# A change to a kernel

A Trainium2 kernel in raw Bass. Each change is traced through the code before it is run; then its result is given, and at the end why.

## The kernel

This version passes the check below. Parts that the changes do not touch are left out, as marked.

~~~python
from contextlib import ExitStack
import concourse.bass as bass
from concourse import mybir
F32 = mybir.dt.float32
I32 = mybir.dt.int32
ALU = mybir.AluOpType
ACT = mybir.ActivationFunctionType
AX = mybir.AxisListType
P = 128
BATCH, SEQ, DM = 32, 256, 128
TOK = BATCH * SEQ
DI = 256
NH = DI // P
NST = 16
L = 32
CH = SEQ // L
NC = BATCH * CH
NI = 32
TAPS = 4
BLK = 512
NBLK = TOK // BLK
BB = BLK // SEQ
CB = BLK // L
TB = BLK // P
NT = TOK // P
NE = 8
FF = 256
FH = FF // P
ROW = DM + 1
# ... lines 30 to 43 stand in the diff
        def sem(name):
            return ctx.enter_context(nc.semaphore(name))
        bank = [ctx.enter_context(nc.psum_tensor(f"bank{n}", [P, 512], F32)) for n in range(8)]
        u_reg = sb("u_reg", [P, NH * NI * NC])
# ... lines 48 to 54 stand in the diff
        leave = o_reg[:, :].rearrange("p (h i m) -> p h i m", h=NH, i=NI)
        z_rows = t_reg[:, :].rearrange("p (t w) -> p t w", w=ROW)
        hT = o_reg[:, :].rearrange("p (k n) -> p k n", n=BLK)
        xn = e_reg[:, :].rearrange("p (t d) -> p t d", d=DM)
# ... lines 59 to 61 left out
        acc = [[work[:, 3100 + 512 * (2 * r + h):3100 + 512 * (2 * r + h + 1)] for h in range(NH)]
               for r in range(3)]
# ... lines 64 to 72 stand in the diff
        small = sb("small", [P, 16 + 64 + 64])
        in_b_sb = small[:, 0:4]
# ... lines 75 to 80 left out
        gam = small[:, 112:113]
        bet = small[:, 113:114]
        tap_bias = small[:, 114:116]
        outb = sb("outb", [P, DM])
        ident = sb("ident", [P, P])
        decay = sb("decay", [P, NI])
        first_mask = sb("first_mask", [P, BATCH, CH])
        stats = [sb(f"stats{r}", [P, TB, 6]) for r in range(2)]
        mv = [sb(f"mv{r}", [P, TB, 2]) for r in range(2)]
        rs = [sb(f"rs{r}", [P, 6, TB]) for r in range(2)]
        half_neg = sb("half_neg", [P, TB])
        logits = sb("logits", [P, NE, NT])
        top_p = sb("top_p", [P, NT])
        slot = sb("slot", [P, NT], I32)
        tile_expert = sb("tile_expert", [P, SLOT_TILES], I32)
        sc = u_reg
# ... lines 97 to 104 left out
        pw_f = sc[:, 1280:2304].rearrange("p (h n t) -> p h n t", h=NH, n=NST)
        pw = sc[:, 256:2304]
# ... lines 107 to 118 stand in the diff
        w1T = u_reg[:, 2 * GW:3 * GW]
        w2T = u_reg[:, 3 * GW:4 * GW]
# ... lines 121 to 124 left out
        hs12 = u_reg[:, v0 + 32:v0 + 59]
# ... lines 126 to 155 stand in the diff
        def _(sp):
# ... lines 157 to 160 left out
            for k in range(NBLK):
                if k >= 2:
                    sp.wait_ge(S["a_mm"], k - 1)
                sp.dma_start(xT_sb[k % 2], xT[:, k * BLK:(k + 1) * BLK]).then_inc(S[f"xT_in{k % 2}"], 16)
# ... lines 165 to 175 stand in the diff
            sp.dma_start(n1[:, 0, :, :], sw1.rearrange("(h p) d -> p h d", p=P)).then_inc(S["w_in"], 16)
            for e in range(NE):
                sp.dma_start(n1[:, 1 + e, :, :], ew1[e].rearrange("(h p) d -> p h d", p=P)).then_inc(S["w_in"], 16)
# ... lines 179 to 206 stand in the diff
            pe.wait_ge(S["params_in"], 16 * NPAR)
# ... lines 208 to 250 left out
            def x2(k):
                pe.wait_ge(S[f"cT_in{k % 2}"], 16 * (k // 2 + 1))
                if k:
                    pe.wait_ge(S["c_gate"], NH * k)
                else:
                    pe.wait_ge(S["b_evac"], 2 * NI)
                for h in range(NH):
                    last = mm(bank[h][:, :], w_in[:, DI + h * P:DI + (h + 1) * P], xT_sb[k % 2], start=True, stop=True)
                last.then_inc(S["c_x2"], 1)
            def project(k):
                pe.wait_ge(S["c_mul"], NH * (k + 1))
                if k >= 2:
# ... lines 263 to 269 stand in the diff
                pe.wait_ge(S["c_z"], TB * (k + 1))
                if k >= 2:
                    pe.wait_ge(S["c_hT"], k - 1)
                for j in range(TB):
                    last = nc.tensor.transpose(bank[4 + k % 2][:, j * P:(j + 1) * P], z_rows[:, TB * k + j, 0:DM],
                                               ident[:, :])
                last.then_inc(S["c_zt"], 1)
            def route(k):
                pe.wait_ge(S["c_hT"], k + 1)
                if k:
                    pe.wait_ge(S["c_lg"], k)
                for j in range(TB):
                    last = mm(bank[6][:, NE * j:NE * (j + 1)], hT[:, k, j * P:(j + 1) * P], w_rt[:, :],
# ... lines 283 to 299 stand in the diff
            for g in range(9):
# ... lines 301 to 332 left out
            pe.wait_ge(S["r_dve"], R_LAST)
# ... lines 334 to 386 stand in the diff
            act.wait_ge(S["params_in"], 16 * NPAR)
            af(dt_, logdt, ACT.Exp).then_inc(S["tb_act"], 1)
# ... lines 389 to 402 stand in the diff
                    act.wait_ge(S["a_conv"], 6 * (k - 1))
                if k >= 3:
                    act.wait_ge(S["a_tr"], NH * (k - 2))
                for h in range(NH):
                    ps = bank[2 * (k % 2) + h][:, :]
                    af(x1p[k % 2][h][:, :, TAPS - 1:], ps.rearrange("p (b t) -> p b t", b=BB), ACT.Identity,
                       bias=in_b_sb[:, h:h + 1]).then_inc(S["a_evac"], 1)
                    af(acc[k % 3][h], ps, ACT.Identity, bias=tap_bias[:, h:h + 1],
                       scale=conv_w_sb[:, h, TAPS - 1:TAPS]).then_inc(S["a_evac"], 1)
# ... lines 412 to 417 stand in the diff
                act.wait_ge(S["a_conv"], 6 * (k + 1))
# ... lines 419 to 428 left out
            def gates(k):
                act.wait_ge(S["c_x2"], k + 1)
                if k >= 2:
                    act.wait_ge(S["c_mul"], NH * (k - 1))
                elif k == 0:
                    act.wait_ge(S["b_y"], NI)
                    act.wait_ge(S["fill_in"], 16 * (SLOT_TILES // FILL + 1))
                for h in range(NH):
                    af(gate[k % 2][h], bank[h][:, :], ACT.Silu, bias=in_b_sb[:, 2 + h:3 + h]).then_inc(S["c_gate"], 1)
# ... lines 438 to 449 stand in the diff
                act.wait_ge(S["w_t"], g + 1)
                both = u_reg[:, 2 * GW:4 * GW]
                af(both[:, 512 * g:512 * (g + 1)], bank[2 + g % 2][:, :], ACT.Copy).then_inc(S["w_c"], 1)
            for k in range(NBLK):
# ... lines 454 to 456 left out
                for h in range(FH):
                    af(h1[k % 2][h], bank[2 * (k % 2) + h][:, :], ACT.Silu).then_inc(S["s_act"], 1)
            def known(v):
# ... lines 460 to 483 stand in the diff
            n_tb = [0]
            def table(ins):
                ins.then_inc(S["tb_dve"], 1)
# ... lines 487 to 492 stand in the diff
            dtb = dt_.rearrange("p (h a) -> p h a", a=1).broadcast_to([P, NH, NST])
            table(v.tensor_tensor(a_, aexp, dtb, ALU.mult))
# ... lines 495 to 505 left out
            table(v.tensor_tensor(flat(pw_f), wide(a_), times(t_fwd), ALU.mult))
            dve.wait_ge(S["tb_act"], 3)
# ... lines 508 to 514 stand in the diff
            table(v.tensor_copy(dsrc.rearrange("p (h n) -> p h n", h=NH), pw_f[:, :, :, L - 1]))
            settled()
            for h in range(NH):
                table(v.tensor_reduce(kpad[:, h, 0:L], ksrc[:, h, :, :].rearrange("p n t -> p t n"), AX.X, ALU.add))
                table(v.transpose(etr[:, h, :, :].rearrange("p n i -> p (n i)"), esrc[:, h, :, :].rearrange("p n t -> p (n t)")))
                table(v.transpose(otr[:, h, :, :].rearrange("p t i -> p (t i)"), osrc[:, h, :, :].rearrange("p t s -> p (t s)")))
# ... lines 521 to 533 stand in the diff
                    v.tensor_copy(enter[rows, h, :, 32 * q + 16 * h:32 * q + 16 * h + 16],
                                  etr[rows, h, :, :].rearrange("p n i -> p i n")).then_inc(S["tb_place_dve"], 1)
# ... lines 536 to 545 left out
            def spread(k):
                dve.wait_ge(S["a_silu"], NH * (k + 1))
# ... lines 548 to 554 stand in the diff
            conv(0)
# ... lines 556 to 571 left out
            def gather(k):
# ... lines 573 to 590 stand in the diff
                if k >= 2:
                    dve.wait_ge(S["c_rs"], k - 1)
# ... lines 593 to 595 left out
            def normalise(k):
                dve.wait_ge(S["c_rs"], k + 1)
# ... lines 598 to 627 stand in the diff
            cnt = rsm[:, 128:136]
# ... lines 629 to 631 left out
            base = rsm[:, 160:168]
            w8 = rsm[:, 168:176]
# ... lines 634 to 639 stand in the diff
                return ap.rearrange("p (e a) -> p e a", a=1).broadcast_to([P, NE, NT])
# ... lines 641 to 667 left out
            r_step(v.tensor_tensor(rt[4], rt[4], over_t(base), ALU.add))
# ... lines 669 to 674 stand in the diff
            r_step(v.tensor_reduce(ef, ej, AX.X, ALU.add))
# ... lines 676 to 699 left out
            for k in range(NBLK):
                dve.wait_ge(S["s_dn"], k + 1)
                xv = xn[:, TB * k:TB * (k + 1), :]
                v.tensor_tensor(xv, bank[4 + k % 2][:, :].rearrange("p (j d) -> p j d", j=TB), xv,
# ... lines 704 to 757 stand in the diff
            g.dma_start(outb[:, :], out_b.rearrange("(a d) -> a d", a=1).broadcast_to([P, DM])).then_inc(S["fill_in"], 16)
            g.memset(work[:, 1024:3096], 0.0).then_inc(S["consts"], 1)
            g.iota(t_rev, pattern=[[-1, L]], base=L - 1, channel_multiplier=0,
                   allow_small_or_imprecise_dtypes=True).then_inc(S["consts"], 1)
            g.iota(t_fwd, pattern=[[1, L]], base=1, channel_multiplier=0,
                   allow_small_or_imprecise_dtypes=True).then_inc(S["consts"], 1)
            g.memset(ident[:, :], 0.0).then_inc(S["consts"], 1)
            g.memset(first_mask[:, :, :], 1.0).then_inc(S["consts"], 1)
            g.memset(half_neg[:, :], -0.5).then_inc(S["consts"], 1)
            pool.wait_ge(S["consts"], 6)
# ... lines 768 to 783 stand in the diff
                g.tensor_tensor(decay_row[r], first_mask[:, :, :].rearrange("p b c -> p (b c)"),
# ... lines 785 to 789 left out
            with pool.Fori(1, NI // 2) as j:
# ... lines 791 to 802 stand in the diff
            def multiply(k):
# ... lines 804 to 812 stand in the diff
            pool_chain = sem("pool_chain")
            def chain(ins):
                ins.then_inc(pool_chain, 1)
                n_p[0] += 1
                pool.wait_ge(pool_chain, n_p[0])
            def rstd(k):
# ... lines 819 to 823 left out
                chain(g.tensor_tensor(t[:, 1, :], t[:, 0, :], half_neg[:, :], ALU.pow))
# ... lines 825 to 836 stand in the diff
                rstd(k)
            pool.wait_ge(S["c_z"], TB * NBLK)
# ... lines 839 to 872 stand in the diff
    from concourse.bass_utils import run_bass_kernel_spmd as run
    a = {k: np.asarray(v) for k, v in inputs.items()}
    rows = np.ascontiguousarray(a["L0_attn_x"].reshape(TOK, DM))
# ... lines 876 to 894 left out
~~~

## The check

Each version is built for the chip and then run in the instruction-level simulator with its race detector on. The run must end, and the outputs must be finite and agree with the reference within bounds. A version can fail by a data race, a semaphore race, a deadlock, NaN or inf, wrong values, a read of memory that it has not written, or a refusal by the build. The simulator fills memory that was never written with NaN and refuses most reads of bytes that still belong to an earlier tile. The race detector takes semaphore waits and drains, with what follows from them, as order. Queue order serves between TensorE's matmuls and transposes, except in the row-tile case below; on another engine it does not order a compute instruction's write after an earlier compute instruction's read, whatever the distance. It also counts as data races, when nothing orders them, two engines on one PSUM bank and 32-partition quadrant, reads included; two matmuls from different row tiles of one tiling mode into one bank and quadrant; and two Pool instructions in which different Q7 cores both read or both write the same 16 partitions, the cores being counted from each operand's start partition. A wait on an engine's compute instruction covers its earlier compute instructions. Most reads of SBUF or PSUM bytes last written under another tensor's name are refused, padding included.

## Change 1, to the kernel above

~~~diff
--- before.py
+++ after.py
@@ -30,14 +30,16 @@
 SLOT_TILES = NT + NE
 PADW = SEQ + TAPS - 1
 EPS = 1e-5
+GRP = 8
 FILL = SLOT_TILES // 3
 def build(nc, xT, x, in_wT, in_b, conv_w, conv_b, a_log, b_par, c_par, log_dt, out_wT, out_b,
           sw1, sw2, ew1, ew2, routerT, gamma, beta, out):
     sorted_rows = nc.dram_tensor("sorted_rows", (SLOT_TILES * P, ROW), F32).ap()
     routed_out = nc.dram_tensor("routed_out", (TOK + SLOT_TILES * P, DM), F32).ap()
-    x_tiles = x.rearrange("(k j p) d -> k p j d", j=TB, p=P)
-    out_tiles = out.rearrange("(k j p) d -> k p j d", j=TB, p=P)
-    routed_tiles = routed_out[0:TOK, :].rearrange("(k j p) d -> k p j d", j=TB, p=P)
+    x_tiles = x.rearrange("(k p j) d -> k p j d", j=TB, p=P)
+    out_tiles = out.rearrange("(k p j) d -> k p j d", j=TB, p=P)
+    routed_tiles = routed_out[0:TOK, :].rearrange("(k p j) d -> k p j d", j=TB, p=P)
+    sorted_slots = sorted_rows.rearrange("(p j) w -> p j w", p=P)
     with ExitStack() as ctx:
         def sb(name, shape, dt=F32):
             return ctx.enter_context(nc.sbuf_tensor(name, shape, dt))
@@ -48,7 +50,7 @@
         t_reg = sb("t_reg", [P, NT * ROW])
         e_reg = sb("e_reg", [P, NH * NI * P])
         o_reg = sb("o_reg", [P, NH * NI * P])
-        work = sb("work", [P, 6272])
+        work = sb("work", [P, 7168])
         u_all = u_reg[:, :].rearrange("p (h i c) -> p h i c", h=NH, i=NI)
         toep = t_reg[:, 0:NH * NI * P].rearrange("p (h i m) -> p h i m", h=NH, i=NI)
         enter = e_reg[:, :].rearrange("p (h i m) -> p h i m", h=NH, i=NI)
@@ -64,9 +66,10 @@
         decay_row = [work[:, 1024 + 256 * r:1280 + 256 * r] for r in range(2)]
         states = [work[:, 1536 + 256 * r:1792 + 256 * r] for r in range(2)]
         gate = [[work[:, 1024 + 512 * (2 * r + h):1536 + 512 * (2 * r + h)] for h in range(NH)] for r in range(2)]
-        yT = [[work[:, 3072 + 512 * (2 * r + h):3584 + 512 * (2 * r + h)] for h in range(NH)] for r in range(2)]
-        x_in = [sb(f"x_in{r}", [P, TB, DM]) for r in range(2)]
-        res = [work[:, 5120 + 512 * r:5632 + 512 * r].rearrange("p (j d) -> p j d", j=TB) for r in range(2)]
+        yT = [[work[:, 3072 + 512 * (2 * r + h):3584 + 512 * (2 * r + h)] for h in range(NH)] for r in range(3)]
+        late = sb("late", [P, 2048])
+        x_in = [late[:, 512 * r:512 * r + 512].rearrange("p (j d) -> p j d", j=TB) for r in range(2)]
+        res = [work[:, 6144 + 512 * r:6656 + 512 * r].rearrange("p (j d) -> p j d", j=TB) for r in range(2)]
         w_in = sb("w_in", [P, 2 * DI])
         w_out = sb("w_out", [P, NH, DM])
         w_rt = sb("w_rt", [P, NE])
@@ -107,12 +110,12 @@
         esrc = sc[:, 2304:3328].rearrange("p (h n t) -> p h n t", h=NH, n=NST)
         ksrc = sc[:, 3328:4352].rearrange("p (h n t) -> p h n t", h=NH, n=NST)
         kpad = sc[:, 4352:4480].rearrange("p (h t) -> p h t", h=NH)
+        windows = [bass.AP(sc[:, :].tensor, 4352 + 64 * h, [[NH * NI * NC, P], [1, L], [1, L]]) for h in range(NH)]
         osrc = sc[:, 4480:6528].rearrange("p (h t s) -> p h t s", h=NH, s=32)
         dsrc = sc[:, 6528:6560]
         ttr = sc[:, 6592:8640].rearrange("p (h t i) -> p h t i", h=NH, i=NI)
         etr = sc[:, 8640:9664].rearrange("p (h n i) -> p h n i", h=NH, i=NI)
-        otr = sc[:, 9664:11712].rearrange("p (h t i) -> p h t i", h=NH, i=NI)
-        tsrc = sc[:, 11712:13760].rearrange("p (h t s) -> p h t s", h=NH, s=32)
+        otr = late[:, :].rearrange("p (h t i) -> p h t i", h=NH, i=NI)
         GW = (1 + NE) * FF
         nat1 = u_reg[:, 0:GW]
         nat2 = u_reg[:, GW:2 * GW]
@@ -126,30 +129,31 @@
         nhs12 = u_reg[:, v0 + 64:v0 + 91]
         s12 = u_reg[:, v0:v0 + 27]
         rt = [work[:, 512 * n:512 * (n + 1)].rearrange("p (e t) -> p e t", e=NE) for n in range(6)]
-        rsm = sb("rsm", [P, 640])
+        rsm = work[:, 4736:5376]
         lead_mask = work[:, 3072:3584].rearrange("p (e t) -> p e t", e=NE)
         tri = work[:, 3584:3712]
         ones = work[:, 3712:3840]
         h1 = [[u_reg[:, v0 + 128 + 512 * (2 * r + h):v0 + 640 + 512 * (2 * r + h)] for h in range(FH)] for r in range(2)]
-        zt = [sb(f"zt{r}", [P, ROW]) for r in range(4)]
-        hb = [work[:, 128 * r:128 * r + 128] for r in range(2)]
-        ab = [work[:, 256 + 256 * r:512 + 256 * r] for r in range(2)]
-        aT = [work[:, 768 + 256 * r:1024 + 256 * r] for r in range(2)]
-        yt = [work[:, 1280 + 128 * r:1408 + 128 * r] for r in range(4)]
-        yb = [work[:, 2048 + 512 * r:2560 + 512 * r].rearrange("p (j d) -> p j d", j=TB) for r in range(2)]
-        ob = [work[:, 3072 + 512 * r:3584 + 512 * r].rearrange("p (j d) -> p j d", j=TB) for r in range(2)]
+        zt = [z_rows[:, m, :] for m in range(GRP)]
+        ids = sb("ids", [P, GRP], I32)
+        hb = [work[:, 128 * r:128 * r + 128] for r in range(4)]
+        w1s = [work[:, 512 + 256 * r:768 + 256 * r] for r in range(4)]
+        ab = [work[:, 1536 + 256 * r:1792 + 256 * r] for r in range(4)]
+        yt = [work[:, 2560 + 128 * r:2688 + 128 * r] for r in range(GRP)]
+        yb = [work[:, 3584 + 512 * r:4096 + 512 * r].rearrange("p (j d) -> p j d", j=TB) for r in range(4)]
+        ob = [work[:, 5632 + 512 * r:6144 + 512 * r].rearrange("p (j d) -> p j d", j=TB) for r in range(3)]
         fill = work[:, 2048:2048 + FILL * ROW].rearrange("p (j w) -> p j w", w=ROW)
         S = {n: sem(n) for n in (
-            "params_in", "consts", "tb_act", "tb_dve", "tb_zero", "tb_place_act", "tb_place_dve", "tb_place_pool",
+            "params_in", "consts", "tb_act", "tb_dve", "tb_zero", "tb_zero_dve", "tb_place_act", "tb_place_dve", "tb_place_pool",
             "xT_in0", "xT_in1", "a_mm", "a_evac", "a_conv", "a_silu", "a_tr",
             "b_s", "b_y", "b_h", "b_d0", "b_evac",
             "x_in0s", "x_in1s", "cT_in0", "cT_in1", "c_x2", "c_gate", "c_ytr", "c_mul", "c_xb", "c_out", "c_r",
             "c_st", "c_ag", "c_rs", "c_xn", "c_z", "c_zt", "c_hT", "c_l", "c_lg",
             "r_dve", "r_exp", "r_pe", "r_cst", "fill_in", "unused", "scat",
             "w_in", "w_q", "w_t", "w_c", "s_up", "s_act", "s_dn", "s_add",
-            "d_in0", "d_in1", "d_in2", "d_in3", "d_t", "d_h", "d_up", "d_act", "d_t2", "d_at", "d_o", "d_y",
-            "d_sc0", "d_sc1", "d_sc2", "d_sc3",
-            "e_in0", "e_in1", "e_y", "e_st", "e_ag", "e_rs", "e_n", "e_out0", "e_out1")}
+            "d_in0", "d_in1", "d_t", "d_h", "d_w", "d_id", "d_up", "d_act", "d_o", "d_y",
+            *(f"d_sc{m}" for m in range(8)), "e_in0", "e_in1", "e_in2", "e_in3", "e_y", "e_st", "e_ag", "e_rs", "e_n",
+            "e_out0", "e_out1", "e_out2")}
         NPAR = 12
         block = ctx.enter_context(nc.Block())
         @block.sync
@@ -165,11 +169,12 @@
             for k in range(NBLK):
                 if k < 2:
                     sp.wait_ge(S["a_mm"], NBLK - 1 + k)
+                    sp.wait_ge(S["tb_place_pool"], 8)
                 else:
                     sp.wait_ge(S["c_x2"], k - 1)
                     sp.wait_ge(S["c_r"], k - 1)
                 sp.dma_start(xT_sb[k % 2], xT[:, k * BLK:(k + 1) * BLK]).then_inc(S[f"cT_in{k % 2}"], 16)
-                sp.dma_start(x_in[k % 2][:, :, :], x_tiles[k]).then_inc(S[f"x_in{k % 2}s"], 16)
+                sp.dma_start(x_in[k % 2], x_tiles[k]).then_inc(S[f"x_in{k % 2}s"], 16)
             sp.wait_ge(S["c_ytr"], NH * NBLK)
             n1 = nat1.rearrange("p (e h d) -> p e h d", h=FH, d=DM)
             n2 = nat2.rearrange("p (e f) -> p e f", f=FF)
@@ -179,28 +184,30 @@
             sp.dma_start(n2[:, 0, :], sw2).then_inc(S["w_in"], 16)
             sp.dma_start(n2[:, 1:, :], ew2.rearrange("e d f -> d e f")).then_inc(S["w_in"], 16)
             sp.wait_ge(S["scat"], 16 * NT)
-            def load(j, q, r):
+            def load(q, half):
                 if not (isinstance(q, int) and q == 0):
-                    sp.wait_ge(S[f"d_sc{r}"], 16 * q)
-                sp.dma_start(zt[r][:, :], sorted_rows[bass.ds(j * P, P), :]).then_inc(S[f"d_in{r}"], 16)
-            for r in range(4):
-                load(r, 0, r)
-            with sp.Fori(1, SLOT_TILES // 4) as q:
-                for r in range(4):
-                    load(q * 4 + r, q, r)
-            for r in range(4):
-                sp.wait_ge(S[f"d_sc{r}"], 16 * (SLOT_TILES // 4))
-            for k in range(NBLK + 1):
+                    sp.wait_ge(S["d_t"], q * GRP - 4 + 4 * half)
+                    sp.wait_ge(S["d_id"], q * 2 - 1 + half)
+                sp.dma_start(z_rows[:, 4 * half:4 * half + 4, :],
+                             sorted_slots[:, bass.ds(q * GRP + 4 * half, 4), :]).then_inc(S[f"d_in{half}"], 16)
+            load(0, 0)
+            load(0, 1)
+            with sp.Fori(1, SLOT_TILES // GRP) as q:
+                load(q, 0)
+                load(q, 1)
+            for m in range(GRP):
+                sp.wait_ge(S[f"d_sc{m}"], 16 * (SLOT_TILES // GRP))
+            for k in range(NBLK + 3):
                 if k < NBLK:
-                    if k >= 2:
-                        sp.wait_ge(S["e_n"], TB * (k - 1))
-                    sp.dma_start(yb[k % 2], routed_tiles[k]).then_inc(S[f"e_in{k % 2}"], 16)
-                if k >= 1:
-                    m = k - 1
+                    if k >= 4:
+                        sp.wait_ge(S["e_n"], TB * (k - 3))
+                    sp.dma_start(yb[k % 4], routed_tiles[k]).then_inc(S[f"e_in{k % 4}"], 16)
+                if k >= 3:
+                    m = k - 3
                     sp.wait_ge(S["e_n"], TB * (m + 1))
-                    sp.dma_start(out_tiles[m], ob[m % 2]).then_inc(S[f"e_out{m % 2}"], 16)
-            for r in range(2):
-                sp.wait_ge(S[f"e_out{r}"], 16 * (NBLK // 2))
+                    sp.dma_start(out_tiles[m], ob[m % 3]).then_inc(S[f"e_out{m % 3}"], 16)
+            for r in range(3):
+                sp.wait_ge(S[f"e_out{r}"], 16 * ((NBLK + 2 - r) // 3))
         @block.tensor
         def _(pe):
             mm = nc.tensor.matmul
@@ -263,7 +270,7 @@
                     pe.wait_ge(S["c_r"], k - 1)
                 for j in range(TB):
                     for h in range(NH):
-                        last = mm(bank[2 + k % 2][:, j * P:(j + 1) * P], yT[k % 2][h][:, j * P:(j + 1) * P],
+                        last = mm(bank[2 + k % 2][:, j * P:(j + 1) * P], yT[k % 3][h].rearrange("p (m j) -> p j m", j=TB)[:, j, :],
                                   w_out[:, h, :], start=(h == 0), stop=(h == NH - 1))
                 last.then_inc(S["c_out"], 1)
             def turn_z(k):
@@ -283,17 +290,18 @@
                               start=True, stop=True)
                 last.then_inc(S["c_l"], 1)
             x2(0)
-            for k in range(NBLK + 2):
-                if k + 1 < NBLK:
-                    x2(k + 1)
+            x2(1)
+            for k in range(NBLK + 3):
                 if k < NBLK:
                     project(k)
-                if 1 <= k <= NBLK:
-                    turn_z(k - 1)
-                if k >= 2:
-                    route(k - 2)
+                if k + 2 < NBLK:
+                    x2(k + 2)
+                if 2 <= k < NBLK + 2:
+                    turn_z(k - 2)
+                if k >= 3:
+                    route(k - 3)
             pe.wait_ge(S["r_dve"], 9)
-            pe.wait_ge(S["r_cst"], 5)
+            pe.wait_ge(S["r_cst"], 8)
             mm(bank[7][:, :], tri, rt[1].rearrange("p e t -> p (e t)"), start=True, stop=True)
             mm(bank[5][:, :], ones, rt[1].rearrange("p e t -> p (e t)"), start=True, stop=True).then_inc(S["r_pe"], 1)
             tv = tern[:, :]
@@ -334,53 +342,43 @@
             def known(v):
                 return isinstance(v, int)
             def turn(j, q, r):
-                pe.wait_ge(S[f"d_in{r}"], (q + 1) * 16)
+                pe.wait_ge(S[f"d_in{r // 4}"], (q + 1) * 16)
                 if not (known(j) and j < 2):
                     pe.wait_ge(S["d_h"], j - 1)
                 nc.tensor.transpose(bank[r % 2][:, 0:P], zt[r][:, 0:DM], ident[:, :]).then_inc(S["d_t"], 1)
             def expert_up(j, r):
-                e = pe.value_load(tile_expert[0:1, bass.ds(j, 1)], min_val=0, max_val=NE - 1)
                 pe.wait_ge(S["d_h"], j + 1)
+                pe.wait_ge(S["d_w"], j + 1)
                 if not (known(j) and j < 2):
                     pe.wait_ge(S["d_act"], j - 1)
-                mm(bank[2 + r % 2][:, 0:FF], hb[r % 2], w1T[:, bass.ds(e * FF + FF, FF)],
-                   start=True, stop=True).then_inc(S["d_up"], 1)
-            def turn_hidden(j, r):
-                pe.wait_ge(S["d_act"], j + 1)
-                if not (known(j) and j < 2):
-                    pe.wait_ge(S["d_at"], j - 1)
                 for h in range(FH):
-                    last = nc.tensor.transpose(bank[4 + r % 2][:, h * P:(h + 1) * P], ab[r % 2][:, h * P:(h + 1) * P],
-                                               ident[:, :])
-                last.then_inc(S["d_t2"], 1)
+                    last = mm(bank[2 + r % 2][:, h * P:(h + 1) * P], w1s[r % 4][:, h * P:(h + 1) * P], hb[r % 4],
+                              start=True, stop=True)
+                last.then_inc(S["d_up"], 1)
             def expert_down(j, r):
                 e = pe.value_load(tile_expert[0:1, bass.ds(j, 1)], min_val=0, max_val=NE - 1)
-                pe.wait_ge(S["d_at"], j + 1)
+                pe.wait_ge(S["d_act"], j + 1)
                 if not (known(j) and j < 2):
                     pe.wait_ge(S["d_y"], j - 1)
                 for h in range(FH):
-                    last = mm(bank[6 + r % 2][:, 0:DM], aT[r % 2][:, h * P:(h + 1) * P],
+                    last = mm(bank[4 + r % 2][:, 0:DM], ab[r % 4][:, h * P:(h + 1) * P],
                               w2T[:, bass.ds(e * FF + (FF + h * P), DM)], start=(h == 0), stop=(h == FH - 1))
                 last.then_inc(S["d_o"], 1)
             def pe_steps(j0, q, first=False):
-                for r in range(4):
+                for r in range(GRP):
                     turn(j0 + r, q, r)
-                    if not first or r >= 1:
-                        expert_up(j0 + r - 1, (r - 1) % 4)
                     if not first or r >= 2:
-                        turn_hidden(j0 + r - 2, (r - 2) % 4)
-                    if not first or r >= 3:
-                        expert_down(j0 + r - 3, (r - 3) % 4)
+                        expert_up(j0 + (r - 2), (r - 2) % GRP)
+                    if not first or r >= 4:
+                        expert_down(j0 + (r - 4), (r - 4) % GRP)
             pe_steps(0, 0, first=True)
-            with pe.Fori(1, SLOT_TILES // 4) as q:
-                pe_steps(q * 4, q)
+            with pe.Fori(1, SLOT_TILES // GRP) as q:
+                pe_steps(q * GRP, q)
             n = SLOT_TILES
-            expert_up(n - 1, 3)
-            turn_hidden(n - 2, 2)
-            expert_down(n - 3, 1)
-            turn_hidden(n - 1, 3)
-            expert_down(n - 2, 2)
-            expert_down(n - 1, 3)
+            for m in range(4):
+                if m < 2:
+                    expert_up(n - 2 + m, GRP - 2 + m)
+                expert_down(n - 4 + m, GRP - 4 + m)
         @block.scalar
         def _(act):
             af = nc.scalar.activation
@@ -389,14 +387,6 @@
             af(aexp, alog, ACT.Exp).then_inc(S["tb_act"], 1)
             act.wait_ge(S["tb_dve"], 6)
             af(pw, pw, ACT.Exp).then_inc(S["tb_act"], 1)
-            act.wait_ge(S["tb_zero"], 6)
-            act.wait_ge(S["tb_dve"], TB_TR)
-            for h in range(NH):
-                for q in range(4):
-                    rows = slice(32 * q, 32 * q + 32)
-                    af(toep[rows, h, :, 32 * q:32 * q + 32],
-                       ttr[rows, h, :, :].rearrange("p t i -> p i t")[:, :, ::-1],
-                       ACT.Copy).then_inc(S["tb_place_act"], 1)
             def evac(k):
                 act.wait_ge(S["a_mm"], k + 1)
                 if k >= 2:
@@ -412,6 +402,14 @@
             act.wait_ge(S["consts"], 8)
             act.wait_ge(S["tb_dve"], 7)
             evac(0)
+            act.wait_ge(S["tb_zero_dve"], 1)
+            act.wait_ge(S["tb_dve"], TB_TR)
+            for h in range(NH):
+                for q in range(4):
+                    rows = slice(32 * q, 32 * q + 32)
+                    af(toep[rows, h, :, 32 * q:32 * q + 32],
+                       ttr[rows, h, :, :].rearrange("p t i -> p i t")[:, :, ::-1],
+                       ACT.Copy).then_inc(S["tb_place_act"], 1)
             for k in range(NBLK):
                 if k + 1 < NBLK:
                     evac(k + 1)
@@ -438,12 +436,22 @@
             def norm_T(k):
                 act.wait_ge(S["c_zt"], k + 1)
                 af(hT[:, k, :], bank[4 + k % 2][:, :], ACT.Identity, bias=bet, scale=gam).then_inc(S["c_hT"], 1)
+            def ffn_norm(k):
+                act.wait_ge(S["c_xn"], TB * (k + 1))
+                if k == 0:
+                    act.wait_ge(S["r_cst"], 1)
+                for j in range(TB):
+                    af(z_rows[:, TB * k + j, 0:DM], xn[:, TB * k + j, :], ACT.Copy,
+                       scale=rs[k % 2][:, 4, j:j + 1]).then_inc(S["c_z"], 1)
             gates(0)
-            for k in range(NBLK + 1):
-                if k + 1 < NBLK:
-                    gates(k + 1)
-                if k >= 1:
-                    norm_T(k - 1)
+            gates(1)
+            for k in range(NBLK + 2):
+                if 1 <= k <= NBLK:
+                    ffn_norm(k - 1)
+                if k + 2 < NBLK:
+                    gates(k + 2)
+                if 2 <= k:
+                    norm_T(k - 2)
             act.wait_ge(S["r_dve"], 2)
             af(rt[0], rt[0], ACT.Exp).then_inc(S["r_exp"], 1)
             for g in range(9):
@@ -460,24 +468,32 @@
                 return isinstance(v, int)
             def d_norm(j, r):
                 act.wait_ge(S["d_t"], j + 1)
-                if not (known(j) and j < 2):
-                    act.wait_ge(S["d_up"], j - 1)
-                af(hb[r % 2], bank[r % 2][:, 0:P], ACT.Identity, bias=bet, scale=gam).then_inc(S["d_h"], 1)
+                if not (known(j) and j < 4):
+                    act.wait_ge(S["d_up"], j - 3)
+                af(hb[r % 4], bank[r % 2][:, 0:P], ACT.Identity, bias=bet, scale=gam).then_inc(S["d_h"], 1)
             def d_silu(j, r):
                 act.wait_ge(S["d_up"], j + 1)
-                if not (known(j) and j < 2):
-                    act.wait_ge(S["d_t2"], j - 1)
-                af(ab[r % 2], bank[2 + r % 2][:, 0:FF], ACT.Silu).then_inc(S["d_act"], 1)
+                if not (known(j) and j < 4):
+                    act.wait_ge(S["d_o"], j - 3)
+                af(ab[r % 4], bank[2 + r % 2][:, 0:FF], ACT.Silu).then_inc(S["d_act"], 1)
+            def act_steps(j0, first=False):
+                for r in range(GRP):
+                    d_norm(j0 + r, r)
+                    if not first or r >= 2:
+                        d_silu(j0 + (r - 2), (r - 2) % GRP)
             act.wait_ge(S["r_dve"], R_LAST)
-            for r in range(4):
-                d_norm(r, r)
-                if r:
-                    d_silu(r - 1, r - 1)
-            with act.Fori(1, SLOT_TILES // 4) as q:
-                for r in range(4):
-                    d_norm(q * 4 + r, r)
-                    d_silu(q * 4 + (r - 1), (r - 1) % 4)
-            d_silu(SLOT_TILES - 1, 3)
+            act_steps(0, first=True)
+            with act.Fori(1, SLOT_TILES // GRP) as q:
+                act_steps(q * GRP)
+            d_silu(SLOT_TILES - 2, GRP - 2)
+            d_silu(SLOT_TILES - 1, GRP - 1)
+            for k in range(NBLK):
+                act.wait_ge(S["e_rs"], k + 1)
+                if k >= 3:
+                    act.wait_ge(S[f"e_out{k % 3}"], 16 * (k // 3))
+                for j in range(TB):
+                    af(ob[k % 3][:, j, :], yb[k % 4][:, j, :], ACT.Identity, bias=rs[k % 2][:, 3, j:j + 1],
+                       scale=rs[k % 2][:, 1, j:j + 1]).then_inc(S["e_n"], 1)
         @block.vector
         def _(dve):
             v = nc.vector
@@ -487,6 +503,8 @@
                 n_tb[0] += 1
             def settled():
                 dve.wait_ge(S["tb_dve"], n_tb[0])
+            v.memset(toep, 0.0).then_inc(S["tb_zero_dve"], 1)
+            v.memset(enter, 0.0).then_inc(S["tb_zero_dve"], 1)
             dve.wait_ge(S["params_in"], 16 * NPAR)
             table(v.tensor_tensor(tap_bias, in_b_sb[:, 0:NH], conv_w_sb[:, :, TAPS - 1], ALU.mult))
             dve.wait_ge(S["tb_act"], 2)
@@ -508,7 +526,7 @@
             table(v.tensor_tensor(tap_bias, tap_bias, conv_b_sb, ALU.add))
             table(v.tensor_tensor(flat(esrc), flat(pw_r), wide(db), ALU.mult))
             table(v.tensor_tensor(flat(ksrc), flat(pw_r), wide(wk), ALU.mult))
-            dve.wait_ge(S["tb_zero"], 6)
+            dve.wait_ge(S["tb_zero"], 2)
             for h in range(NH):
                 table(v.tensor_tensor(osrc[:, h, :, 16 * h:16 * h + 16], pw_f[:, h, :, :].rearrange("p n t -> p t n"),
                                       cpar[:, h, :].rearrange("p (a n) -> p a n", a=1).broadcast_to([P, L, NST]), ALU.mult))
@@ -521,13 +539,10 @@
             table(v.transpose(decay[:, :], dsrc))
             settled()
             for h in range(NH):
-                for t in range(L):
-                    table(v.tensor_copy(tsrc[:, h, t, :], kpad[:, h, t:t + L]))
-            settled()
-            for h in range(NH):
-                table(v.transpose(ttr[:, h, :, :].rearrange("p t i -> p (t i)"), tsrc[:, h, :, :].rearrange("p t s -> p (t s)")))
+                table(v.transpose(ttr[:, h, :, :], windows[h]))
             assert n_tb[0] == TB_TR, n_tb[0]
             settled()
+            dve.wait_ge(S["tb_zero_dve"], 2)
             for h in range(NH):
                 for q in range(4):
                     rows = slice(32 * q, 32 * q + 32)
@@ -548,7 +563,6 @@
                 if k == 0:
                     dve.wait_ge(S["tb_place_dve"], 8)
                     dve.wait_ge(S["tb_place_act"], 8)
-                    dve.wait_ge(S["tb_place_pool"], 8)
                 for h in range(NH):
                     v.transpose(u_all[:, h, :, CB * k:CB * (k + 1)].rearrange("p i c -> p c i"),
                                 acc[k % 3][h].rearrange("p (c t) -> p c t", t=L)).then_inc(S["a_tr"], 1)
@@ -573,18 +587,18 @@
                 if k == 0:
                     dve.wait_ge(S["b_evac"], 2 * NI)
                     dve.wait_ge(S["fill_in"], 16 * (SLOT_TILES // FILL + 1))
-                if k >= 2:
-                    dve.wait_ge(S["c_out"], k - 1)
-                for h in range(NH):
-                    v.transpose(yT[k % 2][h].rearrange("p (c t) -> p c t", t=L),
+                if k >= 3:
+                    dve.wait_ge(S["c_out"], k - 2)
+                for h in range(NH):
+                    v.transpose(yT[k % 3][h].rearrange("p (c t) -> p c t", t=L),
                                 u_all[:, h, :, CB * k:CB * (k + 1)].rearrange("p i c -> p c i")).then_inc(S["c_ytr"], 1)
             def residual(k):
                 dve.wait_ge(S["c_out"], k + 1)
                 dve.wait_ge(S["c_xb"], k + 1)
                 if k >= 2:
-                    dve.wait_ge(S["c_z"], TB * (k - 1))
+                    dve.wait_ge(S["c_xn"], TB * (k - 1))
                 v.tensor_tensor(res[k % 2], bank[2 + k % 2][:, :].rearrange("p (j d) -> p j d", j=TB),
-                                x_in[k % 2][:, :, :], ALU.add).then_inc(S["c_r"], 1)
+                                x_in[k % 2], ALU.add).then_inc(S["c_r"], 1)
                 dve.wait_ge(S["c_r"], k + 1)
                 for j in range(TB):
                     v.bn_stats(stats[k % 2][:, j, :], res[k % 2][:, j, :]).then_inc(S["c_st"], 1)
@@ -598,30 +612,28 @@
                 for j in range(TB):
                     v.tensor_scalar(xn[:, TB * k + j, :], res[k % 2][:, j, :], mv[k % 2][:, j, 0:1],
                                     rs[k % 2][:, 1, j:j + 1], ALU.subtract, ALU.mult).then_inc(S["c_xn"], 1)
-                for j in range(TB):
-                    v.tensor_scalar(z_rows[:, TB * k + j, 0:DM], res[k % 2][:, j, :], mv[k % 2][:, j, 0:1],
-                                    rs[k % 2][:, 5, j:j + 1], ALU.subtract, ALU.mult).then_inc(S["c_z"], 1)
             def keep_logits(k):
                 dve.wait_ge(S["c_l"], k + 1)
                 v.tensor_copy(logits[:, :, TB * k:TB * (k + 1)].rearrange("p e j -> p j e"),
                               bank[6][:, 0:TB * NE].rearrange("p (j e) -> p j e", e=NE)).then_inc(S["c_lg"], 1)
             gather(0)
-            for k in range(NBLK + 3):
+            gather(1)
+            for k in range(NBLK + 4):
+                if k + 2 < NBLK:
+                    gather(k + 2)
                 if k < NBLK:
                     residual(k)
-                if k + 1 < NBLK:
-                    gather(k + 1)
                 if 1 <= k <= NBLK:
                     normalise(k - 1)
-                if k >= 3:
-                    keep_logits(k - 3)
+                if k >= 4:
+                    keep_logits(k - 4)
             n_r = [0]
             def r_step(ins):
                 ins.then_inc(S["r_dve"], 1)
                 n_r[0] += 1
                 dve.wait_ge(S["r_dve"], n_r[0])
             dve.wait_ge(S["c_lg"], NBLK)
-            dve.wait_ge(S["r_cst"], 5)
+            dve.wait_ge(S["r_cst"], 8)
             dve.wait_ge(S["c_out"], NBLK)
             mx = rsm[:, 0:64]
             best = rsm[:, 64:128]
@@ -634,6 +646,8 @@
             one8 = rsm[:, 176:184]
             sumexp = rsm[:, 192:256]
             posf = rsm[:, 256:320]
+            slot_lo = rsm[:, 480:544].bitcast(I32)
+            slot_hi = rsm[:, 544:608].bitcast(I32)
             jf = rsm[:, 320:320 + SLOT_TILES]
             ef = rsm[:, 400:400 + SLOT_TILES]
             def over_t(ap):
@@ -669,6 +683,12 @@
             r_step(v.tensor_tensor(rt[4], rt[4], rt[1], ALU.mult))
             r_step(v.tensor_reduce(posf, by_t(rt[4]), AX.X, ALU.add))
             r_step(v.tensor_copy(slot[:, :], posf))
+            r_step(v.tensor_scalar(slot_lo, slot[:, :], P - 1, None, ALU.bitwise_and))
+            r_step(v.tensor_scalar(slot_hi, slot[:, :], 7, None, ALU.arith_shift_right))
+            r_step(v.tensor_copy(posf, slot_lo))
+            r_step(v.tensor_copy(sumexp, slot_hi))
+            r_step(v.scalar_tensor_tensor(out=slot[:, :], in0=posf, scalar=float(SLOT_TILES), in1=sumexp,
+                                          op0=ALU.mult, op1=ALU.add))
             ej = work[:, 4096:4096 + SLOT_TILES * NE].rearrange("p (j e) -> p j e", e=NE)
             r_step(v.tensor_tensor(ej, jf.rearrange("p (j a) -> p j a", a=1).broadcast_to([P, SLOT_TILES, NE]),
                                    upto.rearrange("p (a e) -> p a e", a=1).broadcast_to([P, SLOT_TILES, NE]), ALU.is_ge))
@@ -704,54 +724,52 @@
                                 ALU.add).then_inc(S["s_add"], 1)
             def known(x_):
                 return isinstance(x_, int)
-            def d_hidden(j, r):
-                dve.wait_ge(S["d_t2"], j + 1)
-                if not (known(j) and j < 2):
-                    dve.wait_ge(S["d_o"], j - 1)
-                v.tensor_copy(aT[r % 2], bank[4 + r % 2][:, 0:FF]).then_inc(S["d_at"], 1)
+            def fetch(j, q, r):
+                e = dve.value_load(tile_expert[0:1, bass.ds(j, 1)], min_val=0, max_val=NE - 1)
+                if not (known(j) and j < 4):
+                    dve.wait_ge(S["d_up"], j - 3)
+                v.tensor_copy(w1s[r % 4], w1T[:, bass.ds(e * FF + FF, FF)]).then_inc(S["d_w"], 1)
+                if r % 4 == 0:
+                    dve.wait_ge(S[f"d_in{r // 4}"], (q + 1) * 16)
+                    if not (known(q) and q == 0):
+                        for m in range(4):
+                            dve.wait_ge(S[f"d_sc{r + m}"], q * 16)
+                    v.tensor_copy(ids[:, r:r + 4], z_rows[:, r:r + 4, DM:ROW].bitcast(I32)
+                                  .rearrange("p t a -> p (t a)")).then_inc(S["d_id"], 1)
             def d_rows(j, q, r):
                 dve.wait_ge(S["d_o"], j + 1)
                 if not (known(q) and q == 0):
                     dve.wait_ge(S[f"d_sc{r}"], q * 16)
-                v.tensor_copy(yt[r], bank[6 + r % 2][:, 0:DM]).then_inc(S["d_y"], 1)
-            def dve_steps(j0, q, last=False):
-                for r in range(4):
-                    if not last or r < 3:
-                        d_hidden(j0 + (r + 1), (r + 1) % 4)
-                    d_rows(j0 + r, q, r)
-            d_hidden(0, 0)
-            dve_steps(0, 0)
-            with dve.Fori(1, SLOT_TILES // 4 - 1) as q:
-                dve_steps(q * 4, q)
-            dve_steps(SLOT_TILES - 4, SLOT_TILES // 4 - 1, last=True)
-            dve.wait_ge(S["d_y"], SLOT_TILES)
+                v.tensor_copy(yt[r], bank[4 + r % 2][:, 0:DM]).then_inc(S["d_y"], 1)
+            def dve_steps(j0, q, first=False):
+                for r in range(GRP):
+                    fetch(j0 + r, q, r)
+                    if r >= 4:
+                        d_rows(j0 + (r - 4), q, r - 4)
+                    elif not first:
+                        d_rows(j0 + (r - 4), q - 1, r + 4)
+            dve_steps(0, 0, first=True)
+            dve_steps(GRP, 1)
+            with dve.Fori(2, SLOT_TILES // GRP) as q:
+                dve_steps(q * GRP, q)
+            for m in range(4):
+                d_rows(SLOT_TILES - 4 + m, SLOT_TILES // GRP - 1, 4 + m)
             def e_sum(k):
-                dve.wait_ge(S[f"e_in{k % 2}"], 16 * (k // 2 + 1))
-                for j in range(TB):
-                    v.scalar_tensor_tensor(out=yb[k % 2][:, j, :], in0=yb[k % 2][:, j, :],
+                dve.wait_ge(S[f"e_in{k % 4}"], 16 * (k // 4 + 1))
+                for j in range(TB):
+                    v.scalar_tensor_tensor(out=yb[k % 4][:, j, :], in0=yb[k % 4][:, j, :],
                                            scalar=top_p[:, TB * k + j:TB * k + j + 1], in1=xn[:, TB * k + j, :],
                                            op0=ALU.mult, op1=ALU.add).then_inc(S["e_y"], 1)
+                if k >= 2:
+                    dve.wait_ge(S["e_rs"], k - 1)
                 for j in range(TB):
                     dve.wait_ge(S["e_y"], TB * k + j + 1)
-                    v.bn_stats(stats[k % 2][:, j, :], yb[k % 2][:, j, :]).then_inc(S["e_st"], 1)
-                if k >= 2:
-                    dve.wait_ge(S["e_rs"], k - 1)
-                    dve.wait_ge(S["e_n"], TB * (k - 1))
+                    v.bn_stats(stats[k % 2][:, j, :], yb[k % 4][:, j, :]).then_inc(S["e_st"], 1)
                 for j in range(TB):
                     dve.wait_ge(S["e_st"], TB * k + j + 1)
                     v.bn_aggr(mv[k % 2][:, j, :], stats[k % 2][:, j, :]).then_inc(S["e_ag"], 1)
-            def e_norm(k):
-                dve.wait_ge(S["e_rs"], k + 1)
-                if k >= 2:
-                    dve.wait_ge(S[f"e_out{k % 2}"], 16 * (k // 2))
-                for j in range(TB):
-                    v.tensor_scalar(ob[k % 2][:, j, :], yb[k % 2][:, j, :], mv[k % 2][:, j, 0:1],
-                                    rs[k % 2][:, 1, j:j + 1], ALU.subtract, ALU.mult).then_inc(S["e_n"], 1)
-            e_sum(0)
-            for k in range(NBLK):
-                if k + 1 < NBLK:
-                    e_sum(k + 1)
-                e_norm(k)
+            for k in range(NBLK):
+                e_sum(k)
         @block.gpsimd
         def _(pool):
             g = nc.gpsimd
@@ -768,16 +786,16 @@
             g.memset(first_mask[:, :, 0:1], 0.0).then_inc(S["consts"], 1)
             g.affine_select(out=ident[:, :], in_=ident[:, :], compare_op=ALU.not_equal, fill=1.0, base=0,
                             pattern=[[-1, P]], channel_multiplier=1).then_inc(S["consts"], 1)
-            for ap in (kpad, osrc, toep, enter, leave):
+            for ap in (kpad, osrc, leave):
                 g.memset(ap, 0.0).then_inc(S["tb_zero"], 1)
-            g.memset(rsm[:, 176:184], 1.0).then_inc(S["tb_zero"], 1)
-            pool.wait_ge(S["tb_zero"], 6)
+            pool.wait_ge(S["tb_zero"], 3)
             pool.wait_ge(S["tb_dve"], TB_TR)
             for h in range(NH):
                 for q in range(4):
                     rows = slice(32 * q, 32 * q + 32)
                     g.tensor_copy(leave[rows, h, :, 32 * q:32 * q + 32],
                                   otr[rows, h, :, :].rearrange("p t i -> p i t")).then_inc(S["tb_place_pool"], 1)
+                    pool.wait_ge(S["tb_place_pool"], 4 * h + q + 1)
             def multipliers(i, r, peel):
                 if not peel:
                     pool.wait_ge(S["b_h"], i - 1)
@@ -791,12 +809,12 @@
                 multipliers(j * 2, 0, False)
                 multipliers(j * 2 + 1, 1, False)
             g.memset(work[:, 2048:2048 + FILL * ROW], 0.0).then_inc(S["unused"], 1)
-            sorted_fill = sorted_rows.rearrange("(n j p) w -> n p j w", j=FILL, p=P)
+            sorted_fill = sorted_rows.rearrange("(p n j) w -> n p j w", j=FILL, p=P)
             for n in range(SLOT_TILES // FILL):
                 pool.wait_ge(S["unused"], n + 1)
                 pool.wait_ge(S["fill_in"], 16 * (n + 1))
-                g.iota(fill[:, :, DM:ROW].bitcast(I32).rearrange("p j a -> p (j a)"), pattern=[[P, FILL]],
-                       base=TOK + n * FILL * P, channel_multiplier=1).then_inc(S["unused"], 1)
+                g.iota(fill[:, :, DM:ROW].bitcast(I32).rearrange("p j a -> p (j a)"), pattern=[[1, FILL]],
+                       base=TOK + n * FILL, channel_multiplier=SLOT_TILES).then_inc(S["unused"], 1)
                 pool.wait_ge(S["unused"], n + 2)
                 g.dma_start(sorted_fill[n], fill).then_inc(S["fill_in"], 16)
             pool.wait_ge(S["fill_in"], 16 * (SLOT_TILES // FILL + 1))
@@ -804,9 +822,9 @@
                 pool.wait_ge(S["c_gate"], NH * (k + 1))
                 pool.wait_ge(S["c_ytr"], NH * (k + 1))
                 for h in range(NH):
-                    g.tensor_tensor(yT[k % 2][h], yT[k % 2][h], gate[k % 2][h], ALU.mult).then_inc(S["c_mul"], 1)
+                    g.tensor_tensor(yT[k % 3][h], yT[k % 3][h], gate[k % 2][h], ALU.mult).then_inc(S["c_mul"], 1)
                 pool.wait_ge(S[f"x_in{k % 2}s"], 16 * (k // 2 + 1))
-                g.tensor_tensor(x_in[k % 2][:, :, :], x_in[k % 2][:, :, :],
+                g.tensor_tensor(x_in[k % 2], x_in[k % 2],
                                 outb[:, :].rearrange("p (a d) -> p a d", a=1).broadcast_to([P, TB, DM]),
                                 ALU.add).then_inc(S["c_xb"], 1)
             n_p = [0]
@@ -825,12 +843,10 @@
                 chain(g.tensor_tensor(t[:, 2, :], t[:, 1, :], t[:, 1, :], ALU.mult))
                 chain(g.tensor_tensor(t[:, 3, :], t[:, 2, :], var, ALU.mult))
                 chain(g.tensor_scalar(t[:, 3, :], t[:, 3, :], EPS, None, ALU.add))
-                chain(g.tensor_tensor(t[:, 4, :], t[:, 3, :], half_neg[:, :], ALU.pow))
-                g.tensor_tensor(t[:, 5, :], t[:, 4, :], t[:, 1, :], ALU.mult).then_inc(S["c_rs"], 1)
-            pool.wait_ge(S["tb_place_pool"], 8)
+                g.tensor_tensor(t[:, 4, :], t[:, 3, :], half_neg[:, :], ALU.pow).then_inc(S["c_rs"], 1)
             multiply(0)
-            g.iota(z_rows[:, :, DM:ROW].bitcast(I32).rearrange("p t a -> p (t a)"), pattern=[[P, NT]], base=0,
-                   channel_multiplier=1).then_inc(S["r_cst"], 1)
+            g.iota(z_rows[:, :, DM:ROW].bitcast(I32).rearrange("p t a -> p (t a)"), pattern=[[BLK, NBLK], [1, TB]], base=0,
+                   channel_multiplier=TB).then_inc(S["r_cst"], 1)
             for k in range(NBLK):
                 if k + 1 < NBLK:
                     multiply(k + 1)
@@ -839,34 +855,39 @@
             pool.wait_ge(S["c_out"], NBLK)
             g.memset(lead_mask, 1.0).then_inc(S["r_cst"], 1)
             g.memset(work[:, 3584:3840], 1.0).then_inc(S["r_cst"], 1)
+            g.memset(rsm[:, 176:184], 1.0).then_inc(S["r_cst"], 1)
             g.iota(rsm[:, 168:176], pattern=[[-1, NE]], base=NE, channel_multiplier=0,
-                   allow_small_or_imprecise_dtypes=True)
+                   allow_small_or_imprecise_dtypes=True).then_inc(S["r_cst"], 1)
             g.iota(rsm[:, 320:320 + SLOT_TILES], pattern=[[1, SLOT_TILES]], base=0, channel_multiplier=0,
-                   allow_small_or_imprecise_dtypes=True)
-            pool.wait_ge(S["r_cst"], 3)
+                   allow_small_or_imprecise_dtypes=True).then_inc(S["r_cst"], 1)
+            pool.wait_ge(S["r_cst"], 6)
             g.memset(lead_mask[:, :, 0:1], 0.0).then_inc(S["r_cst"], 1)
             g.affine_select(out=tri, in_=tri, compare_op=ALU.is_gt, fill=0.0, base=0,
                             pattern=[[1, P]], channel_multiplier=-1).then_inc(S["r_cst"], 1)
             pool.wait_ge(S["fill_in"], 16 * (SLOT_TILES // FILL + 1))
-            pool.wait_ge(S["r_dve"], 24)
+            pool.wait_ge(S["r_dve"], 29)
             for t in range(NT):
                 g.indirect_dma_start(sorted_rows, bass.IndirectOffsetOnAxis(ap=slot[:, t:t + 1], axis=0),
                                      z_rows[:, t, :], None).then_inc(S["scat"], 16)
             def scatter(j, r):
                 pool.wait_ge(S["d_y"], j + 1)
-                g.indirect_dma_start(routed_out, bass.IndirectOffsetOnAxis(ap=zt[r][:, DM:ROW].bitcast(I32), axis=0),
+                pool.wait_ge(S["d_id"], j // 4 + 1)
+                g.indirect_dma_start(routed_out, bass.IndirectOffsetOnAxis(ap=ids[:, r:r + 1], axis=0),
                                      yt[r], None).then_inc(S[f"d_sc{r}"], 16)
             for j in range(SLOT_TILES):
-                scatter(j, j % 4)
+                scatter(j, j % GRP)
             for k in range(NBLK):
                 pool.wait_ge(S["e_ag"], TB * (k + 1))
                 if k >= 2:
                     pool.wait_ge(S["e_n"], TB * (k - 1))
                 t = rs[k % 2]
                 chain(g.tensor_scalar(t[:, 0, :], mv[k % 2][:, :, 1], EPS, None, ALU.add))
-                g.tensor_tensor(t[:, 1, :], t[:, 0, :], half_neg[:, :], ALU.pow).then_inc(S["e_rs"], 1)
-TB_TR = 85
-R_LAST = 28
+                g.tensor_scalar(t[:, 2, :], mv[k % 2][:, :, 0], -1.0, None, ALU.mult).then_inc(pool_chain, 1)
+                n_p[0] += 1
+                chain(g.tensor_tensor(t[:, 1, :], t[:, 0, :], half_neg[:, :], ALU.pow))
+                g.tensor_tensor(t[:, 3, :], t[:, 2, :], t[:, 1, :], ALU.mult).then_inc(S["e_rs"], 1)
+TB_TR = 21
+R_LAST = 33
 def kernel(**inputs):
     import numpy as np
     import concourse.bacc as bacc
~~~

### Trace

1. The hunks in order.
 - Constants and DRAM views: GRP=8; token views become p-major; `sorted_slots` is added.
 - SBUF: `work` grows to 7168 columns, yT has three buffers, and `late` [P,2048] holds x_in and otr. `res` moves to 6144 and `rsm` into work 4736:5376.
 - Table phase: `windows` is a hand-built AP over kpad that replaces tsrc. The toep and enter memsets move to Vector, and the ACT placement follows evac(0).
 - Phase C: pipelines deepen, and z_rows is now written by ACT `ffn_norm`.
 - Routing: five more r_steps, slot renumbering, and r_cst reaches 8.
 - Phase D: groups of 8, zt aliases z_rows, and w1s, ids and fetch are new.
 - Phase E: yb×4, ob×3, with the normalise step on ACT.

2. Constants. SLOT_TILES = 64+8 = 72, so there are 9 groups and FILL = 24. Old TB_TR = 85 contained 64 window copies, and 85−64 = 21 matches. R_LAST goes 28+5 = 33, and the scatter wait 24+5 = 29. NBLK = 16 and TB = 4.

3. Table windows. kpad starts at sc column 4352 with 64 columns per h. The AP reads kpad[h, t+s], shape [P,32,32], with row step NH*NI*NC = 2*32*256 = 16384, the width of u_reg. The largest offset is 62, inside the row. The old tsrc[t,s] = kpad[t+s] is the same. Output `ttr[:, h, :, :]` is [P,32,32] and the input is [P,32,32]. Does the AP's tensor name agree? It is sc's own tensor. Is a 3-D transpose operand legal? The yT transposes already take 3-D operands with (c t) against (c i), so the shape class is in use. kpad columns 32:64 come from Pool memset 1, covered by `tb_zero >= 2`, and columns 0:32 by settled().

4. The zero memsets. Vector zeroes toep (tb_zero_dve 1) and enter (2). toep is in t_reg and enter in e_reg. ACT waits tb_zero_dve>=1 before placing toep, and Vector waits 2 before placing enter. The full transposes write ttr, with its last writer at table 21. Pool waits tb_zero>=3, covering leave. Do t_rev or t_fwd, or xn (e_reg) and z_rows (t_reg), conflict? Those are later phases.

5. ACT placement moved after evac(0). In evac(0), acc and x1p in work are written. work holds acc at 3100..6172 and the consts memset covers 1024:3096, and act waits consts>=8. ACT then needs TB_TR from Vector before silu. On ACT, Vector's table phase waits only for tb_act 2 and 3, issued before evac, so there is no cycle.

6. `late` holds otr at [P,2048], and x_in occupies columns 0:1024. otr is written by Vector, read by Pool for leave (8 increments), and x_in is loaded by sp after `tb_place_pool >= 8`. The Pool loop now waits after each copy, and 8 implies all are complete. The PE reads leave in phase B. One order for it came through the removed `dve.wait_ge(S["tb_place_pool"], 8)`. Does PE still order on leave? Phase B matmuls read leave on unprinted lines. Pool itself places leave before multipliers, in its own queue, and each copy is waited on. In phase B Vector consumes decay_row and Pool's b_d0 signal for the states, before PE's outputs, so Pool's completion precedes b_d0 and the outputs; that chain's lines (PE's are 208 to 250) are left out. Vector's later overwrite of u_reg in `a_tr` writes acc transposes into u_all. otr was formerly in sc (u_reg), so Vector had to wait for Pool; now otr is in `late`, which is why the wait was dropped. etr and ttr remain in u_reg and keep their waits.

7. x_in in `late` is written by DMA, then added by Pool and read by Vector. Its reads sit under name `late`, written as `late`. The k=0,1 loads additionally wait on a_mm.

8. work map in phase C. gate 1024:3072, yT with r=0..2 at 3072..6144, res 6144..7168. Total 7168. yT[2] covers 5120:6144. acc ended at 6172, so res at 6144 overlaps the acc tail. The first res write follows c_out and phase B. fill spans 2048 to 2048+24*129 = 5144, overlapping gate and yT[0..2]. gather(0) waits for fill_in 64, and gates(0) does too. gather(1) and gather(2) follow in the queue.

9. Phase C cycles. PE runs x2(0), x2(1), project(0) and x2(2). x2(k) waits c_gate NH*k, so x2(1) needs gates(0), available. Bank use is bank[h], one set. gates(2) waits c_mul >= 2 (k−1=1 gives 2): multiply(0) is done. Pool multiply(1) needs c_gate 4, ytr 4 and x_in1; gates(1) requires c_x2 2. PE at k=0 runs project(0) (c_mul 2), then x2(2) needs c_gate 4. ACT at k=0 runs gates(2), which needs c_x2 3. At k=1 ffn_norm(0) needs c_xn 4, and Vector normalise(0) happens at k=1 after gather(3) (c_out>=2, k−2=1, so 1) and residual(1) (c_out 2, c_xb 2). project(1) needs c_mul 4 and is free of ACT's ffn_norm(0). rstd(0) on Pool follows multiply(1). So normalise(0) completes. gates(3) needs x2(3), issued after project(1). PE k=2: project(2) needs multiply(2), which needs gates(2), done. turn_z(0) needs c_z 4. norm_T(0) at ACT k=2 comes after ffn_norm(1) and gates(4). gates(4) needs x2(4), issued by PE at k=2 before turn_z(0). ffn_norm(1) needs normalise(1) at Vector k=2, after gather(4) (c_out 3−... k−2 = 2) and residual(2), which needs project(2) and `c_xn` 4. No cycle. route(0) at PE k=3 needs hT 1. keep_logits(0) comes at Vector k=4.

10. rs reuse. ffn_norm(k) reads rs[k%2][:,4], written by rstd(k). rstd(k+2) must wait for ffn_norm(k), and its wait head is on unprinted lines 819-823; the old z wait was likely `c_z` since z was last. The r slices 1 and 4 are both read by then if the wait is on c_z. Is the math right? Old z = (res−mean)*t4*t1, and new z = xn*t4 with xn=(res−mean)*t1: equal. The residual(k) wait changed to c_xn, correct since xn is now the last reader of res. mv is rewritten after c_rs, also with normalise reading mv; bn_aggr(k) on Vector follows residual's c_xn wait.

11. z_rows overlay on toep in t_reg. ffn_norm's ACT write happens after b_y completion; gates(0) waits b_y NI. The iota into z_rows writes column 128 per row on Pool, after multiply(0), and multiply(0) needs gates(0), hence b_y. ACT waits r_cst>=1. The removed tb_place_pool wait is met by the per-copy waits.

12. Token permutation. Block k, partition p, j holds token 512k+4p+j. project reads yT as "p (m j) -> p j m" at j: column 4m+j lands on partition m. Iota gives 512k + j + 4p. turn_z and hT columns stay in tile order, consistent. Output rows match. A stride-4 stationary operand is legal.

13. Slots. slot s = tile j*128+p becomes row p*72+j. bitwise_and with 127 and the shift by 7 take I32 in and out, with immediates P−1 and 7. The skill says immediates of bitvec ops are raw 32-bit patterns; whether the builder encodes an integer immediate suitably the skill does not say. The fused multiply-add has fp32 inputs and an int output, exact below 2^24. posf and sumexp are dead by then: sumexp's reader, the top_p computation, is on unprinted lines, and top_p plausibly precedes. The fill view "(p n j)" gives row p*72+24n+j, and iota base TOK+24n+72p+j is unique. 480..608 lies inside rsm's 640, and ef ends at 472.

14. rsm in work 4736:5376. ej covers 4096+576 = 4672, clear. It overlaps yT[1] and yT[2] (4608:6144). The Pool memset is after c_out 16. xn and res are untouched. rt n=0..5 spans 0:3072. Vector waits r_cst 8: 1+1+1+1+1+1+1+1 = 8, correct. Pool's wait of 6 covers iota through iota.

15. Phase D work: hb 0:512, w1s 512:1536, ab 1536:2560, yt 2560:3584, yb 3584:5632, ob 5632:7168. fetch reads tile_expert after the r_steps. w1s begins only after the s_add part. Is tile_expert[0:1] value_load ordered? Each r_step waits for its own count, the last one for R_LAST. w1T slices are built by w_c on ACT, and Vector waits s_dn, PE output that depends on them; e≥1 needs w_c 9, which PE's later waits establish or which lies in unprinted lines. h1 is in u_reg.

16. Phase D load. The first load overwrites z_rows 0:8 after scat 16*64, all reads done. load(q,0) waits d_t>=8q−4: turn of tiles 8q−8..8q−5 done. d_id>=2q−1 likewise. Half 1 waits 8q and 2q. Does fetch's id read, at r=0 of group q, wait d_in0 16(q+1)? Yes. The ids slots r..r+3 wait d_sc at 16q. scatter m of group q−1 must be issued by Pool, which needs d_y for tile 8(q−1)+m. Fetch at r=4, group q needs d_sc4..7 ≥16q, that is tiles 8q−4..8q−1 written by d_rows issued at r=0..3 of group q: earlier, fine. At r=0 it needs tiles 8q−8..8q−5, issued at r=4..7 of group q−1: fine. scatter(j) waits d_id j//4+1, met. dve_steps(GRP, 1) runs d_rows(q−1=0) without waits.

17. Phase D cycle. d_rows(j) needs d_o, PE expert_down(j), issued after turn(j+4) and expert_up(j+2). turn(j+4) needs load and d_h(j+2). expert_up(j+2) needs d_w j+3: fetch(j+4) precedes d_rows(j). fetch(j+4) needs d_up(j+1). Turn(8q) needs load(q,0), which needs d_id 2q−1 and d_t 8q−4, both earlier. ACT d_norm(j+4) needs d_up j+1, and d_silu(j+2) needs d_o j−1: expert_down(j−2) done. Fine. Bank 4/5 reuse waits d_y j−1. Banks 0/1 wait d_h j−1, banks 2/3 d_act j−1. Is bank 4/5 first written after s_add's reads? expert_down(0) waits d_act 1 only. It writes bank 4, previously read by Vector's s_add. Before, banks 6/7 were used for down, and bank 4 for turn_hidden. Now expert_up(0) waits `d_w >= 1`, and fetch(0)'s copy follows the s_add reads on Vector in order; d_w completion covers earlier Vector instructions. That closes it for banks 4 and 5. Banks 0 to 3 had ACT readers of silu, with d_h and d_act in queue; turn(0) writes bank 0 while the shared h1 silu read is ordered by s_dn's own s_act wait.

18. Expert orientation. w1T block is [d, f]; mm(lhsT=w1s[:,hP..], rhs=hb[d, tok]) gives [f, tok], directly the lhsT for down. ab[:, hP..] = [f, tok]. Correct. w1s[r%4] reuse waits d_up(j−3), tile j−4's up: closed. ab reuse waits d_o j−3. hb[r%4] waits d_up j−3. yt waits d_sc.

19. hb writes work 0:512 while rt[0] is dead: ACT waits R_LAST, yet scatter reads slot only. w1s and ab overwrite rt similarly. Are ones/tri inside yb? yb DMA is late. Does yb's DMA write overlap rsm, read by Vector? Later, after d_sc. top_p is separate.

20. Phase E. sp loads yb[k%4] after e_n 4(k−3): block k−4 normalised. e_sum(k) writes yb itself. ob on ACT: scale t1, bias −mean*t1 from Pool. Chain: t2 has then_inc(pool_chain) with n_p bumped and no wait; the next chain waits the total, covering both. e_rs follows. e_sum's bn_stats(k) write over stats[k%2] waits e_rs k−1. mv rewrite: Pool read done with e_rs(k−2)... `e_rs >= k−1` covers block k−2. rs[k%2] rewrite waits e_n 4(k−1). e_out semaphores: ob[k%3] waits 16*(k//3). Final waits: r=0 18//3=6, r=1 17//3=5, r=2 16//3=5, total 16. sp's e_n 4(k−3) at k=4 and out m=k−3 keep order without a cycle.

21. routed_out reads by sp: it waits all d_sc m ≥ 144, 16*9. Space: removed x_in 4 KiB, zt 2.06 KiB and rsm 2.5 KiB; added late 8 KiB, work 3.5 KiB and ids. Net about +3 KiB. Known: u_reg 65536, t_reg 33024, e_reg 32768, o_reg 32768, work 28672, late 8192 = 200960 B. Others: w_in 2048, w_out 1024, w_rt 32, small 576, outb 512, ident 512, decay 128, first_mask 1024, stats 192, mv 64, rs 192, half_neg 16, logits 2048, top_p 256, slot 256, tile_expert 288, ids 32 = 9200. The sum is 210160 B, against about 208 KiB = 212992. The remaining roughly 2,700 B must hold any unprinted tensors; xT_sb is not printed, and it probably aliases work 0:1024. This is tight but not shown to overflow.

22. Weighing. The riskiest new access is x_in over otr in `late`, closed by `sp.wait_ge(S["tb_place_pool"], 8)`; next are the integer slot ops and the dropped leave gate. No printed line shows a failure, so the forecast is a pass, with residual doubt on space and the unseen phase B lines.

Verdict before the run: it passes the check (chance of passing: 69 in 100).

### Result

The version passed the check.

## Why change 1 passed

A near version failed with a data race:

~~~text
RaceCondition: Single-core race (core 0)
WRITE(late) without proper synchronization with prior op READ(late) which is Pool instruction #18, but this WRITE is only synchronized with Pool instructions through #16. The current op is SDMA packets on HWDGE queue of SP (qSPDynamicHW) engines 0,1,2,3,4,5,6,7,8,9,10,11,12,13,14,15 (#29 on engine 0).
Prior Instruction I-4462 :  PL TensorCopy wait:S[tb_dve]>=21 out=[dt.float32@o_reg_set:[[8192, 32], [128, 32], [1, 32]]] in=[dt.float32@late_set:[[2048, 32], [1, 32], [32, 32]]]  update:S[tb_place_pool]++1
[cut]
~~~

From that version to this one (the hunks that bear on the fault; 6 others are left out):

~~~diff
--- before.py
+++ after.py
@@ -170,4 +170,5 @@
                 if k < 2:
                     sp.wait_ge(S["a_mm"], NBLK - 1 + k)
+                    sp.wait_ge(S["tb_place_pool"], 8)
                 else:
                     sp.wait_ge(S["c_x2"], k - 1)
@@ -794,4 +796,5 @@
                     g.tensor_copy(leave[rows, h, :, 32 * q:32 * q + 32],
                                   otr[rows, h, :, :].rearrange("p t i -> p i t")).then_inc(S["tb_place_pool"], 1)
+                    pool.wait_ge(S["tb_place_pool"], 4 * h + q + 1)
             def multipliers(i, r, peel):
                 if not peel:
~~~

The easiest place to break is `late`. Its 2048 columns first hold `otr`, which eight Pool copies read to fill `leave`; then `x_in` takes columns 0:1024 of the same bytes by DMA. The loads for k=0 and 1 are gated by `a_mm`, which tells only that phase A matmuls ended and nothing about Pool's eight copies. The added `sp.wait_ge(S["tb_place_pool"], 8)` holds them until all eight copies have completed. Later loads follow in the same queue.

The near version lacked that line. Its message names a WRITE(late) by SP's DMA queue against the READ(late) of a Pool TensorCopy from `late_set` into `o_reg_set`, which increments `tb_place_pool`. The write was ordered with Pool only through #16, and the read is #18. That is the `x_in` load over an `otr` copy. Before the change `x_in` had tensors of its own and `otr` lay in `u_reg`, so this pair did not exist.

The rule, from the check and the message, is that an overwrite by another engine or queue needs a wait that follows from the earlier read's completion, or a drain with what follows from it. The two hunks add that wait and a wait after each copy.

On a chip. No chip run of this version is shown, and a pass in the simulator leaves that open.

The trace in hindsight. The forecast was right. Step 6 decided it with `tb_place_pool >= 8`, and step 22 named the same access.

False details: step 9 says gather(3) needs "c_out>=2"; k−2 = 1, so it waits for 1. Step 14 gives "yT[1] and yT[2] (4608:6144)"; yT[1] starts at 4096. Step 21 says "zt 2.06 KiB"; 4·129·4 = 2064 B, about 2.02 KiB. Step 4 counts `t_rev` and `t_fwd` among later phases, but Pool fills them at the start and the table phase reads `t_fwd`. Step 16 says that `dve_steps(GRP, 1)` runs its first `d_rows` "without waits"; only the `d_sc` waits are skipped, and the `d_o` wait stays. None moves the verdict.

Steps 6, 10, 13, 15 and 17 rested partly on left-out lines: the order of PE's `leave` reads, the head of `rstd`, the last reader of `sumexp`, the w1T and h1 waits. The pass settles those for the simulator, and also the builder's acceptance of the integer slot operations and the space total.

To carry over. When a buffer is moved into memory that an earlier phase used, list that phase's last readers on every engine and find, for the first DMA that overwrites it, a wait that follows from each reader's completion. A semaphore from another engine's matmuls does not by itself cover Pool's reads.
